# A change to a kernel

A Trainium2 kernel in raw Bass. Each change is traced through the code before it is run; then its result is given, and at the end why.

## The inputs

From the reference program:

~~~python
kernel_name = 'mk_macaron_d1_jaxref_r8_ea3fe9'
_drawn_inputs = setup_inputs
def setup_inputs(seed: int=0):
    np.random.seed(seed)
    _w = jnp.asarray
    def _L0_attn_setup():
        import jax, jax.numpy as jnp
        import numpy as np
        import math
        WINDOW = 64
        N_HEAD = 16
        key = jax.random.key(seed)
        ks = jax.random.split(key, 5)
        B, L, D = (2, 512, 128)
        s = 0.02
        return {'x': jax.random.normal(ks[0], (B, L, D), dtype=jnp.float32), 'Wq': jax.random.normal(ks[1], (D, D), dtype=jnp.float32) * s, 'bq': jnp.zeros((D,), jnp.float32), 'Wk': jax.random.normal(ks[2], (D, D), dtype=jnp.float32) * s, 'bk': jnp.zeros((D,), jnp.float32), 'Wv': jax.random.normal(ks[3], (D, D), dtype=jnp.float32) * s, 'bv': jnp.zeros((D,), jnp.float32), 'Wo': jax.random.normal(ks[4], (D, D), dtype=jnp.float32) * s, 'bo': jnp.zeros((D,), jnp.float32)}
    _L0_attn_in = _L0_attn_setup()
    def _L0_ffn_setup():
        import jax, jax.numpy as jnp
        import numpy as np
        B, L, D = (2, 128, 128)
        HID, E, K = (256, 8, 2)
        key = jax.random.key(seed)
        ks = jax.random.split(key, 4)
        std = 0.02
        return {'x': jax.random.normal(ks[0], (B, L, D), dtype=jnp.float32), 'router_scale': jnp.ones((D,), dtype=jnp.float32), 'router_w': jax.random.normal(ks[1], (D, E), dtype=jnp.float32) * std, 'gating_w': jax.random.normal(ks[2], (E, 2, HID, D), dtype=jnp.float32) * std, 'linear_w': jax.random.normal(ks[3], (E, HID, D), dtype=jnp.float32) * std, 'per_expert_scale': jnp.ones((E,), dtype=jnp.float32)}
    _L0_ffn_in = _L0_ffn_setup()
    _d = {'L0_attn_x': _L0_attn_in['x'], 'L0_attn_Wq': _L0_attn_in['Wq'], 'L0_attn_bq': _L0_attn_in['bq'], 'L0_attn_Wk': _L0_attn_in['Wk'], 'L0_attn_bk': _L0_attn_in['bk'], 'L0_attn_Wv': _L0_attn_in['Wv'], 'L0_attn_bv': _L0_attn_in['bv'], 'L0_attn_Wo': _L0_attn_in['Wo'], 'L0_attn_bo': _L0_attn_in['bo'], 'L0_ffn_router_scale': _L0_ffn_in['router_scale'], 'L0_ffn_router_w': _L0_ffn_in['router_w'], 'L0_ffn_gating_w': _L0_ffn_in['gating_w'], 'L0_ffn_linear_w': _L0_ffn_in['linear_w'], 'L0_ffn_per_expert_scale': _L0_ffn_in['per_expert_scale']}
    _x0 = _d['L0_attn_x']
    _d['L0_attn_x'] = jax.random.normal(jax.random.fold_in(jax.random.key(seed), 1), (16, 256, 128), dtype=_x0.dtype)
    del _x0
    return _d
def setup_inputs(seed=0):
    import zlib
    import numpy as np
    out = dict(_drawn_inputs(seed))
    spreads = {'L0_attn_bq': (0.0, 0.8),
     'L0_attn_bk': (0.0, 0.8),
     'L0_attn_bv': (0.0, 0.381),
     'L0_attn_bo': (0.0, 0.1),
     'L0_ffn_router_scale': (1.0, 0.6),
     'L0_ffn_per_expert_scale': (1.0, 0.6)}
    factors = {'L0_attn_Wq': 8.0,
     'L0_attn_Wk': 8.0,
     'L0_attn_Wv': 8.0,
     'L0_ffn_router_w': 8.0,
     'L0_ffn_gating_w': 8.0,
     'L0_ffn_linear_w': 8.0}
    for name, (base, spread) in spreads.items():
        noise = np.random.default_rng([zlib.crc32(name.encode()), seed]).standard_normal(out[name].shape)
        drawn = base * np.exp(spread * noise) if base else spread * noise
        out[name] = jnp.asarray(drawn.astype(out[name].dtype))
    for name, factor in factors.items():
        out[name] = (out[name] * factor).astype(out[name].dtype)
    return out
~~~

## The kernel

This version passes the check below. Parts that the changes do not touch are left out, as marked.

~~~python
from contextlib import ExitStack
import concourse.bass as bass
from concourse import mybir
F32 = mybir.dt.float32
I32 = mybir.dt.int32
U32 = mybir.dt.uint32
ALU = mybir.AluOpType
ACT = mybir.ActivationFunctionType
AX_X = mybir.AxisListType.X
P = 128
NSEQ, L, D = 16, 256, 128
T = NSEQ * L // P
TG = 4
GROUPS = T // TG
H, DH, W = 16, 8, 64
C = L // W
TS = L // P
ROWS32 = 32
# ... lines 19 to 26 stand in the diff
EW = GW + 2 * D
REGION = NSEQ * L + P
RING = 4
XRING = 2 * RING
SLOTS = -(-((NSEQ * L * TOPK + E * (P - 1)) // P) // XRING) * XRING
SPARE = SLOTS - NSEQ * L * TOPK // P + 1
ROWS = E * REGION + SPARE * P
FILLERS = E + SPARE
PARTS = 4
# ... lines 36 to 39 left out
def need(eng, sem, value):
    if not (isinstance(value, int) and value <= 0):
        eng.wait_ge(sem, value)
class Steps:
    def __init__(self, eng, sem):
        self.eng, self.sem, self.base, self.n = eng, sem, 0, 0
    def __call__(self, ins):
        self.n += 1
        ins.then_inc(self.sem, 1)
        self.eng.wait_ge(self.sem, self.base + self.n)
    def later(self, ins):
        self.n += 1
        ins.then_inc(self.sem, 1)
    def wait(self):
        self.eng.wait_ge(self.sem, self.base + self.n)
# ... lines 55 to 60 left out
def macaron(nc, x, wq, bq, wk, bk, wv, bv, wo, bo, rscale, rw, experts, pes, consts, picks, out):
# ... lines 62 to 66 left out
    with ExitStack() as ctx:
        def sb(name, shape, dt=F32):
            return ctx.enter_context(nc.sbuf_tensor(name, shape, dt))
        def sem(name):
            return ctx.enter_context(nc.semaphore(name))
        X = sb("X", [P, T, D])
        EXP = sb("EXP", [P, E * EW])
        WQ, WK, WV, WO = [sb(name, [P, D]) for name in ("WQ", "WK", "WV", "WO")]
        BQ, BK = sb("BQ", [P, 1]), sb("BK", [P, 1])
        BQS, TINY = sb("BQS", [P, 1]), sb("TINY", [P, 1])
        BV, BVB, BO = sb("BV", [P, 1]), sb("BVB", [P, P]), sb("BO", [P, D])
        RS, RW, RWS = sb("RS", [P, 1]), sb("RW", [P, E]), sb("RWS", [P, E])
# ... lines 79 to 82 left out
        for n in (P, P, P, HQ, E, E, E * (TG * GROUPS + 1), SLOTS * E, E * E, SLOTS, T, FILLERS):
            parts.append(CN[:, o:o + n])
            o += n
        IDN, BEFORE, ONES, HMASK, IOTA, REG0, KTH, SIOTA, TRI, SROW, TOKEN, FROW = parts
        PICKS = sb("PICKS", [P, picks.shape[1]])
# ... lines 88 to 95 stand in the diff
        PVS, RD, OS = sb("PVS", [P, HG, P]), sb("RD", [P, H]), sb("OS", [P, H, DH])
        CW = sb("CW", [P, T, TOPK])
        NHALF, REPS, EULER = sb("NHALF", [P, T]), sb("REPS", [P, T]), sb("EULER", [P, T])
        FILL = sb("FILL", [P, FILLERS, D + 1])
        ALL, LN, RT = [{m: sb(f"{m}_{which}", [P, n]) for m in ("mean", "var", "vareps", "rstd", "msq", "stok", "shift")}
                       for which, n in (("all", T), ("ln", TG), ("rt", TG))]
        BST, BSTR = sb("BST", [P, T // PARTS, 6]), sb("BSTR", [P, TG, 6])
        MSUM, MDIF, M2S = [sb(name, [P, T // PARTS]) for name in ("MSUM", "MDIF", "M2S")]
        XN = sb("XN", [P, TOPK, GROUPS, TG, D + 1])
        XNT = sb("XNT", [P, TG * P])
# ... lines 106 to 126 left out
        AV = [sb(f"AV{i}", [P, HID]) for i in range(2)]
        WG = [sb(f"WG{i}", [P, GW]) for i in range(2)]
        YO = sb("YO", [P, XRING, D])
        XA = sb("XA", [P, TG, D])
        XAT = sb("XAT", [P, L])
        PS = ctx.enter_context(nc.psum_tensor("PS", [P, 8, 512], F32))
        HPS = [PS[:, i, :] for i in range(2)]
        XTP = [PS[:, 2 + i, 0:P] for i in range(2)]
        YPS = [PS[:, 6 + i, 0:D] for i in range(2)]
        ABANK = [PS[:, i, :] for i in range(2)]
        BBANK = [PS[:, 2 + i, :] for i in range(HG)]
        M0, M1 = PS[:, 6, :], PS[:, 7, :]
        ROUTER = [PS[:, 4, :], PS[:, 5, :], PS[:, 6, :]]
        x_loaded = [sem(f"x_loaded{h}") for h in range(PARTS)]
# ... lines 141 to 143 left out
        dve_step, act_step, pool_step = sem("dve_step"), sem("act_step"), sem("pool_step")
        var_ready, rstd_ready, stok_ready = sem("var_ready"), sem("rstd_ready"), sem("stok_ready")
        diff_ready, exp_ready = sem("diff_ready"), sem("exp_ready")
        xn_ready, rt_done, xnt_ready = sem("xn_ready"), sem("rt_done"), sem("xnt_ready")
        lg_done, ind_ready, px_done = sem("lg_done"), sem("ind_ready"), sem("px_done")
        lg_used, px_used = sem("lg_used"), sem("px_used")
# ... lines 150 to 158 left out
        yg_in, yg_used = [[sem(f"{name}{c}") for c in range(TOPK)] for name in ("yg_in", "yg_used")]
        results_in, combined = [sem(f"results_in{g}") for g in range(GROUPS)], sem("combined")
        cw_ready, weighted = sem("cw_ready"), sem("weighted")
        fill_ready, xn2_ready = sem("fill_ready"), sem("xn2_ready")
        lnvar_ready, lnrstd_ready = sem("lnvar_ready"), sem("lnrstd_ready")
        lnshift_ready, bo_ready, bo_added = sem("lnshift_ready"), sem("bo_ready"), sem("bo_added")
# ... lines 165 to 171 stand in the diff
        p01_ready, p23_ready, pv_done, pvs_ready = sem("p01_ready"), sem("p23_ready"), sem("pv_done"), sem("pvs_ready")
        to_done, os_ready, res_done = sem("to_done"), sem("os_ready"), sem("res_done")
# ... lines 174 to 178 left out
        def group(i, ahead):
            g, r = divmod(i + ahead, TG)
            return g if r == 0 and 0 <= g < GROUPS else None
        def part_tiles(h):
            return slice(h * T // PARTS, (h + 1) * T // PARTS)
        def blk(t):
            return 0 <= t < T
        def seq(s):
# ... lines 187 to 192 stand in the diff
        @block.sync
        def _(sp):
            for h in range(PARTS):
                sp.dma_start(X[:, part_tiles(h), :], x_tiles[:, part_tiles(h), :]).then_inc(x_loaded[h], 16)
            for dst, src in ((CN, consts), (RS, rscale), (RW, rw), (PES, pes), (WQ, wq), (WK, wk), (WV, wv),
                             (BQ, bq), (BK, bk), (BV, bv), (BO, bo)):
                sp.dma_start(dst[:, :], src).then_inc(w_loaded, 16)
            sp.dma_start(WO[:, :], wo).then_inc(w_loaded, 16)
            sp.dma_start(PICKS[:, :], picks).then_inc(picks_loaded, 16)
            sp.dma_start(EXP[:, :], experts).then_inc(e_loaded, 16)
            sp.wait_ge(fill_ready, 1)
            sp.dma_start(xs[E * REGION:ROWS, :].rearrange("(n p) d -> p n d", p=P), FILL[:, E:, :]).then_inc(xs_zeroed, 16)
# ... lines 205 to 208 left out
            def ffn(ph):
                sp.wait_ge(tails_ready, ph + 1)
                for e in range(E):
                    r = row_at(row_regs[e], TAILI[0:1, e:e + 1], ROWS - P)
                    sp.dma_start(xs[bass.ds(r, P), :], FILL[:, e, :]).then_inc(tails_zeroed, 16)
                sp.wait_ge(table_ready, ph + 1)
                sp.wait_ge(tails_zeroed, 16 * E * (ph + 1))
                sp.wait_ge(xs_zeroed, 16)
                sp.wait_ge(scattered, 16 * TG * TOPK * GROUPS * (ph + 1))
                def load(i, r):
                    need(sp, ys_out[r], 16 * (i + SLOTS // XRING * ph))
                    row = row_at(row_regs[r], ROWI[0:1, bass.ds(i * XRING + r, 1)], ROWS - P)
                    sp.dma_start(XS[:, r, :], xs[bass.ds(row, P), :]).then_inc(xs_in[r], 16)
# ... lines 222 to 226 left out
                for r in range(XRING):
                    sp.wait_ge(ys_out[r], 16 * (SLOTS // XRING) * (ph + 1))
            def load_results(g, c):
                need(sp, yg_used[c], g)
                sp.dma_start(YG[:, c, :, :], ys_tiles[:, c, tiles(g), :]).then_inc(yg_in[c], 16)
# ... lines 232 to 246 stand in the diff
                for c in range(TOPK):
                    sp.dma_start(XN[:, c, g, :, 0:D], ys_tiles[:, c, tiles(g), :]).then_inc(results_in[g], 16)
            with sp.Fori(0, GROUPS - 1) as g:
                sp.wait_ge(combined, (g + 1) * TG)
                sp.dma_start(out_tiles[:, tiles(g), :], X[:, tiles(g), :]).then_inc(stored, 16)
            for h in range(2):
                t = (GROUPS - 1) * TG + h * TG // 2
                sp.wait_ge(combined, t + TG // 2)
                sp.dma_start(out_tiles[:, t:t + TG // 2, :], X[:, t:t + TG // 2, :]).then_inc(stored, 16)
            sp.wait_ge(stored, 16 * (GROUPS + 1))
        @block.gpsimd
        def _(pool):
            pool.memset(FILL[:, :, :], 0.0).then_inc(pool_consts, 1)
            step = Steps(pool, pool_step)
# ... lines 261 to 269 stand in the diff
                pool.tensor_tensor(rstd, st["vareps"][:, at], NHALF[:, 0:n], ALU.pow).then_inc(rstd_ready, 1)
                pool.wait_ge(rstd_ready, done + 1)
                step(pool.tensor_tensor(msq, rstd, rstd, ALU.mult))
                step(pool.tensor_tensor(msq, msq, st["var"][:, at], ALU.mult))
                step(pool.tensor_tensor(msq, msq, REPS[:, 0:n], ALU.add))
                pool.tensor_tensor(stok, msq, NHALF[:, 0:n], ALU.pow).then_inc(stok_ready, 1)
# ... lines 276 to 282 left out
            def send_tile(place, i):
                for c in range(TOPK):
                    pool.indirect_dma_start(xs, bass.IndirectOffsetOnAxis(ap=IDX[:, place, c, i:i + 1], axis=0),
                                            XN[:, c, place, i, :], None).then_inc(scattered, 16)
# ... lines 287 to 305 left out
            def mask_queries(s):
                pool.wait_ge(q_ready, s + 1)
                for a in range(TS):
                    t = s * TS + a
                    need(pool, r2_done, t - QRING + 1)
                    for h in range(2):
                        q = QS[:, s % 2, a * P + h * W:a * P + (h + 1) * W]
                        ins = pool.tensor_tensor(QM[:, t % QRING, h, :, :], q.unsqueeze(1).broadcast_to([P, HQ, W]),
                                                 HMASK.unsqueeze(2).broadcast_to([P, HQ, W]), ALU.mult)
# ... lines 315 to 320 stand in the diff
            def output_bias(g):
                pool.wait_ge(xa_ready, g + 1)
                pool.wait_ge(bo_ready, 1)
                pool.tensor_tensor(X[:, tiles(g), :], X[:, tiles(g), :],
                                   BO[:, :].unsqueeze(1).broadcast_to([P, TG, D]), ALU.add).then_inc(bo_added, 1)
            def scales_of(g):
                pool.wait_ge(var_ready, PARTS + g + 1)
                router_scales(RT, slice(0, TG), PARTS + g)
                pool.tensor_tensor(RT["shift"][:, :], RT["mean"][:, :], RT["rstd"][:, :], ALU.mult)\
                    .then_inc(shift_ready, 1)
            def attend(i):
                if i % TS == 0 and seq(i // TS + 1):
# ... lines 333 to 343 stand in the diff
                    send_tile(g, part)
                elif g == GROUPS - 1 and part == 0:
                    start_route(GROUPS + g)
                    for part in range(TG):
                        send_tile(g, part)
# ... lines 349 to 354 left out
        def _(pe):
            offsets = [pe.alloc_register(f"weight_offset{r}") for r in range(RING)]
            def transposes_of_router(k, place, bank):
                pe.wait_ge(xn_ready, TG * (k + 1))
                need(pe, xnt_ready, k)
                for i in range(TG):
                    ins = pe.transpose(bank[:, i * P:(i + 1) * P], XN[:, 0, place, i, 0:D], IDN)
                ins.then_inc(rt_done, 1)
            def logits(k, bank):
                need(pe, lg_used, k)
                pe.wait_ge(xnt_ready, k + 1)
                for i in range(TG):
                    ins = pe.matmul(bank[:, i * E:(i + 1) * E], XNT[:, i * P:(i + 1) * P], RWS[:, :],
                                    start=True, stop=True)
                ins.then_inc(lg_done, 1)
# ... lines 370 to 375 left out
            def ffn(ph):
# ... lines 377 to 383 left out
                def gates(s, r):
                    pe.wait_ge(xst_ready, b + s + 1)
                    pe.wait_ge(wg_ready, b + s + 1)
                    for c in range(GW // P):
                        ins = pe.matmul(HPS[r % 2][:, c * P:(c + 1) * P], WG[r % 2][:, c * P:(c + 1) * P],
                                        XST[r % 2][:, :], start=True, stop=True)
                    ins.then_inc(h_done, 1)
                def down(s, r):
# ... lines 392 to 396 left out
                    for c in range(2):
                        ins = pe.matmul(YPS[r % 2], AV[r % 2][:, c * P:(c + 1) * P],
                                        EXP[:, bass.ds(o + (GW + c * D), D)], start=(c == 0), stop=(c == 1))
                    ins.then_inc(y_done, 1)
                def step(i, r):
                    s = i * XRING + r
                    last = isinstance(s, int) and s == SLOTS - 1
                    if not last:
                        transpose_in(s + 1, (r + 1) % XRING, i + (r + 1) // XRING)
                    gates(s, r)
                    if not (isinstance(s, int) and s == 0):
                        down(s - 1, (r - 1) % XRING)
                    load_offset(s, r)
                    if last:
                        down(s, r)
# ... lines 412 to 418 left out
                    step(SLOTS // XRING - 1, r)
            def strip(a):
# ... lines 421 to 429 stand in the diff
                if t % TS == 0 and v // 2 == 0:
                    return pe.matmul(two_halves(ABANK[a % 2], v), queries(t, a, v), own_twice(t, a), start=True, stop=True)
                return pe.matmul(ABANK[a % 2][:, v * P:(v + 1) * P], queries(t, a, v), window(t, a, v), start=True, stop=True)
            def score_t(t, a, v):
                return pe.matmul(BBANK[a][:, v * P:(v + 1) * P], window(t, a, v), queries(t, a, v), start=(v == 0), stop=False,
                                 skip_group_check=True)
            def less_max(t, a, v):
                pick = KINDS + v if t % TS == 0 and v < 2 else v
# ... lines 438 to 484 stand in the diff
                    elif seq(s):
                        pe.wait_ge(v_ready, s + 1)
# ... lines 487 to 493 stand in the diff
                            ins = pe.matmul(M0[:, a * P:(a + 1) * P], XAT[:, a * P:(a + 1) * P], WV[:, :],
                                            start=True, stop=True)
                    if seq(s + 1):
                        if (s + 1) * TS % TG == 0:
                            pe.wait_ge(xa_ready, (s + 1) * TS // TG + 1)
                        for a in range(TS):
                            ins = pe.transpose(M0[:, L + a * P:L + (a + 1) * P], XA[:, (s + 1) * TS % TG + a, :], IDN)
                    if seq(s) or seq(s + 1):
                        ins.then_inc(vx_done, 1)
                elif seq(s):
                    pe.wait_ge(xat_ready, s + 1)
                    pe.matmul(M0[:, 0:L], WQ[:, :], XAT[:, :], start=True, stop=True)
                    pe.matmul(M0[:, L:2 * L], WK[:, :], XAT[:, :], start=True, stop=True).then_inc(qk_done, 1)
            def small_moves(i):
                for n in moved(i):
# ... lines 509 to 515 stand in the diff
                        ins = pe.matmul(M0[:, 2 * P:3 * P], MOP[(i - 1) % 2][:, 1, :], WO[:, :], start=True, stop=True)
                ins.then_inc(mt_done, 1)
            def to_tokens(t):
                pe.wait_ge(pvs_ready, t + 1)
                for b in range(HG):
# ... lines 521 to 541 stand in the diff
                pe.wait_ge(p23_ready, t + 1)
# ... lines 543 to 563 stand in the diff
                stage_bank_free(i)
                if blk(i):
                    need(pe, m01_ready, i + 1)
# ... lines 567 to 581 stand in the diff
            pe.matmul(M1[:, 0:D], BVB[:, :], WO[:, :], start=True, stop=True).then_inc(bvo_done, 1)
            rows_bank, logits_bank, prefixes_bank = ROUTER
# ... lines 584 to 601 left out
        def _(act):
            def router_rows(k, place, bank):
# ... lines 604 to 609 stand in the diff
                def rows(s, r):
                    act.wait_ge(xt_done, b + s + 1)
                    need(act, h_done, b + s - 1)
                    act.copy(XST[r % 2][:, :], XTP[r % 2]).then_inc(xst_ready, 1)
# ... lines 614 to 617 left out
                def step(s, r):
                    if not (isinstance(s, int) and s == SLOTS - 1):
                        rows(s + 1, r + 1)
                    gelu(s, r)
# ... lines 622 to 626 left out
                    for r in range(RING):
                        step(i * RING + r, r)
# ... lines 629 to 640 stand in the diff
                    if seq(s):
                        spread_values(s).then_inc(v_ready, 1)
                    if seq(s + 1):
                        act.copy(XAT[:, :], M0[:, L:2 * L]).then_inc(xat_ready, 1)
                elif seq(s):
                    act.wait_ge(qk_done, s + 1)
# ... lines 647 to 653 stand in the diff
                act.wait_ge(lnshift_ready, g + 1)
                for a in range(TG):
                    ins = normalised(XA[:, a, :], g * TG + a, LN, a)
                ins.then_inc(xa_ready, 1)
            def router_inputs(g):
                act.wait_ge(shift_ready, g + 1)
                act.wait_ge(scattered, 16 * TG * TOPK * GROUPS)
# ... lines 661 to 693 stand in the diff
            act.wait_ge(act_step, 3)
            act.wait_ge(vm_zeroed, 2)
            for i in range(-LEAD, T + TAIL):
# ... lines 697 to 699 left out
            for g in range(DIRECT, GROUPS):
                act.wait_ge(results_in[g], 16 * TOPK)
# ... lines 702 to 704 left out
        def _(dve):
# ... lines 706 to 710 left out
            def moments(st, at, sign=1.0, bst=BST):
                n = at.stop - at.start
                m0, q0, m1, q1 = (bst[:, 0:n, i] for i in (1, 2, 4, 5))
                step.wait()
                step.later(dve.tensor_tensor(MSUM[:, 0:n], m0, m1, ALU.add))
                step.later(dve.tensor_tensor(MDIF[:, 0:n], m0, m1, ALU.subtract))
                step(dve.tensor_tensor(M2S[:, 0:n], q0, q1, ALU.add))
                step.later(dve.tensor_scalar(st["mean"][:, at], MSUM[:, 0:n], 0.5 * sign, None, ALU.mult))
                step(dve.scalar_tensor_tensor(out=MDIF[:, 0:n], in0=MDIF[:, 0:n], scalar=0.25, in1=MDIF[:, 0:n],
                                              op0=ALU.mult, op1=ALU.mult))
                step(dve.scalar_tensor_tensor(out=st["var"][:, at], in0=M2S[:, 0:n], scalar=1.0 / D, in1=MDIF[:, 0:n],
                                              op0=ALU.mult, op1=ALU.add))
                return dve.tensor_scalar(st["vareps"][:, at], st["var"][:, at], LN_EPS, None, ALU.add)
# ... lines 724 to 734 left out
            def scale_logits(k, stok, bank):
                dve.wait_ge(lg_done, k + 1)
                dve.tensor_tensor(LGS[:, :, :], bank[:, 0:TG * E].rearrange("p (t e) -> p t e", e=E),
                                  stok.unsqueeze(2).broadcast_to([P, TG, E]), ALU.mult).then_inc(lg_used, 1)
# ... lines 739 to 741 left out
            def largest_two(g):
                for i in range(TG):
                    step.later(dve.max(TOP[:, i, :], LGS[:, i, :]))
                step.wait()
                dve.tensor_tensor(DL[:, tiles(g)], TOP[:, :, 1], TOP[:, :, 0], ALU.subtract).then_inc(diff_ready, 1)
                for i in range(TG):
                    step.later(dve.max_index(TIX[:, i, :], TOP[:, i, :], LGS[:, i, :]))
            def one_hot(g):
                step.wait()
                step(dve.tensor_copy(IXF[:, :, :], TIX[:, :, 0:TOPK].rearrange("p t c -> p c t")))
                for c in range(TOPK):
                    step.later(dve.tensor_tensor(OH[:, c, tiles(g), :], IOTA.unsqueeze(1).broadcast_to([P, TG, E]),
                                                 IXF[:, c, :].unsqueeze(2).broadcast_to([P, TG, E]), ALU.is_equal))
                step.wait()
                dve.tensor_tensor(IND[:, :, :], OH[:, 0, tiles(g), :], OH[:, 1, tiles(g), :], ALU.add).then_inc(ind_ready, 1)
            def take_prefixes(k, bank):
                dve.wait_ge(px_done, k + 1)
                dve.tensor_copy(PX[:, :, :], bank[:, 0:2 * TG * E].rearrange("p (t e) -> p t e", e=E)).then_inc(px_used, 1)
            def rows_in_regions(k, g, place):
                dve.wait_ge(px_used, k + 1)
                for i in range(TG):
                    step(dve.tensor_tensor(BT[:, i + 1, :], PX[:, TG + i, :], BT[:, i, :], ALU.add))
                step(dve.tensor_tensor(POSM[:, :, :], PX[:, 0:TG, :], BT[:, 0:TG, :], ALU.add))
                step.later(dve.tensor_copy(BT[:, 0, :], BT[:, TG, :]))
                for c in range(TOPK):
                    step.later(dve.tensor_tensor(OHP[:, c, :, :], OH[:, c, tiles(g), :], POSM[:, :, :], ALU.mult))
                step.wait()
                step(dve.tensor_reduce(ROWF[:, :, :], OHP[:, :, :, :], AX_X, ALU.add))
                dve.tensor_scalar(IDX[:, place, :, :], ROWF[:, :, :], 0.0, None, ALU.add).then_inc(idx_ready, 1)
# ... lines 771 to 810 left out
            def ffn(ph):
# ... lines 812 to 840 left out
                gate_columns(2, 2)
                ffn_round(0)
# ... lines 843 to 853 stand in the diff
            def input_stats(g, half):
                if half == 0:
                    need(dve, lnshift_ready, g)
                else:
                    dve.wait_ge(yg_used[TOPK - 1], g + 1)
                step.wait()
                for i in range(half * TG // 2, (half + 1) * TG // 2):
                    step.later(dve.bn_stats(BST[:, i, :], X[:, g * TG + i, :]))
# ... lines 862 to 864 left out
            def combine_last():
                def first_sums(g):
                    dve.wait_ge(results_in[g], 16 * TOPK)
# ... lines 868 to 879 left out
                    for i in range(TG):
                        weighted_sum(g * TG + i, XN[:, 1, g, i, 0:D], 1).then_inc(combined, 1)
# ... lines 882 to 910 stand in the diff
                    dve.wait_ge(bo_added, t // TG + 1)
                    dve.tensor_tensor(X[:, t, :], X[:, t, :], MOP[i % 2][:, 2, :], ALU.add).then_inc(res_done, 1)
                    if t % TG == 0:
# ... lines 914 to 924 stand in the diff
                    moments(RT, slice(0, TG), -1.0, BSTR).then_inc(var_ready, 1)
# ... lines 926 to 936 stand in the diff
            for b in MB:
                step.later(dve.memset(b[:, :].rearrange("p (a c) -> p a c", c=ROWS32)[:, :, KINDS:KINDS + 1], 1.0))
            def part_stats(h):
# ... lines 940 to 943 left out
                moments(ALL, tiles_of_part).then_inc(var_ready, 1)
            def first_rows(k):
                dve.wait_ge(rstd_ready, k * PARTS // GROUPS + 1)
                rows_of(k, k, k, ALL, lambda i: slice(k * TG + i, k * TG + i + 1))
            def first_route(k):
                dve.wait_ge(stok_ready, k * PARTS // GROUPS + 1)
                scale_logits(k, ALL["stok"][:, tiles(k)], ROUTER[1])
                dve.wait_ge(lg_used, k + 1)
# ... lines 952 to 959 left out
            dve.tensor_copy(BVB[:, :], BV[:, :].broadcast_to([P, P])).then_inc(bv_spread, 1)
# ... lines 961 to 982 left out
def kernel(L0_attn_x, L0_attn_Wq, L0_attn_bq, L0_attn_Wk, L0_attn_bk, L0_attn_Wv, L0_attn_bv, L0_attn_Wo,
# ... lines 984 to 988 left out
    def rows(v):
# ... lines 990 to 992 left out
    part, n_k = np.arange(P), TG * GROUPS + 1
# ... lines 994 to 1022 left out
~~~

## The check

Each version is built for the chip and then run in the instruction-level simulator with its race detector on. The run must end, and the outputs must be finite and agree with the reference within bounds. A version can fail by a data race, a semaphore race, a deadlock, NaN or inf, wrong values, a read of memory that it has not written, or a refusal by the build. The simulator fills memory that was never written with NaN and refuses most reads of bytes that still belong to an earlier tile.

## Change 1, to the kernel above

~~~diff
--- before.py
+++ after.py
@@ -19,8 +19,10 @@
 HG = P // ROWS32
 HQ = H // HG
 KINDS = 4
-QRING = 4
-LEAD, TAIL = 11, 10
+QRING = 6
+KRING = 3
+VW = 16
+LEAD, TAIL = 8, 8
 MASKED = -1e9
 E, HID, TOPK = 8, 256, 2
 GW = 2 * HID
@@ -88,8 +90,8 @@
         SEL = PICKS[:, 0:(KINDS + 2) * P].rearrange("p (v k) -> p v k", k=P)
         QS = sb("QS", [P, 2, L])
         QM = sb("QM", [P, QRING, 2, HQ, W])
-        K = sb("K", [P, 2, L])
-        VM = sb("VM", [P, 2, 3, H * ROWS32])
+        K = sb("K", [P, KRING, L])
+        VM = sb("VM", [P, KRING, H, 3, VW])
         MB = [sb(f"MB{i}", [P, P]) for i in range(2)]
         PT = [sb(f"PT{i}", [P, HG, KINDS * P]) for i in range(2)]
         MOP = [sb(f"MOP{i}", [P, 3, P]) for i in range(2)]
@@ -165,7 +167,7 @@
         shift_ready = sem("shift_ready")
         bv_spread, bvo_done = sem("bv_spread"), sem("bvo_done")
         xa_ready, vx_done, xat_ready, v_ready = sem("xa_ready"), sem("vx_done"), sem("xat_ready"), sem("v_ready")
-        vm_ready, vm_zeroed = [sem(f"vm_ready{i}") for i in range(2)], sem("vm_zeroed")
+        vm_ready, vm_zeroed = [sem(f"vm_ready{i}") for i in range(KRING)], sem("vm_zeroed")
         qk_done, q_ready, k_ready, qm_ready = sem("qk_done"), sem("q_ready"), sem("k_ready"), sem("qm_ready")
         s23_done, r2_done, r3_done = sem("s23_done"), sem("r2_done"), sem("r3_done")
         m23_ready, m01_ready, mt_done, mt_ready = sem("m23_ready"), sem("m01_ready"), sem("mt_done"), sem("mt_ready")
@@ -187,6 +189,8 @@
             return 0 <= s < NSEQ
         def two_halves(bank, v):
             return bank[:, v * P:(v + 1) * P].rearrange("p (a q) -> p a q", q=W)
+        def parts_divided(n):
+            return n + n // TS
         def moved(i):
             return [n for n, t in enumerate((i, i - 3, i - 4)) if blk(t)]
         block = ctx.enter_context(nc.Block())
@@ -232,15 +236,15 @@
             ffn(0)
             def middle_values(s):
                 sp.wait_ge(v_ready, s + 1)
-                sp.dma_start(VM[0:W, s % 2, 2, :], VM[W:P, s % 2, 0, :]).then_inc(vm_ready[s % 2], 16)
-                sp.dma_start(VM[W:P, s % 2, 2, :], VM[0:W, s % 2, 1, :]).then_inc(vm_ready[s % 2], 16)
+                sp.dma_start(VM[0:W, s % KRING, :, 2, :], VM[W:P, s % KRING, :, 0, :]).then_inc(vm_ready[s % KRING], 16)
+                sp.dma_start(VM[W:P, s % KRING, :, 2, :], VM[0:W, s % KRING, :, 1, :]).then_inc(vm_ready[s % KRING], 16)
             for c in range(TOPK):
                 load_results(0, c)
             for i in range(-LEAD, T):
-                for c, lag in enumerate((10, 8)):
-                    if (g := group(i, lag)) is not None and g + 1 < GROUPS:
+                if (g := group(i, 8)) is not None and g + 1 < GROUPS:
+                    for c in range(TOPK):
                         load_results(g + 1, c)
-                if i % TS == 1 and seq(i // TS + 1):
+                if i % TS == 0 and seq(i // TS + 1):
                     middle_values(i // TS + 1)
             ffn(1)
             for g in range(GROUPS):
@@ -261,9 +265,9 @@
             step.later(pool.memset(NHALF[:, :], -0.5))
             step.later(pool.memset(REPS[:, :], RMS_EPS))
             step(pool.memset(EULER[:, :], 2.718281828459045))
-            pool.memset(VM[:, :, :, :], 0.0).then_inc(vm_zeroed, 1)
+            pool.memset(VM[:, :, :, :, :], 0.0).then_inc(vm_zeroed, 1)
             pool.wait_ge(vm_zeroed, 1)
-            pool.memset(VM[:, :, :, :].rearrange("p s w (h c) -> p (s w h) c", c=ROWS32)[:, :, DH:DH + 1], 1.0)\
+            pool.memset(VM[:, :, :, :, :].rearrange("p s h w c -> p (s h w) c")[:, :, DH:DH + 1], 1.0)\
                 .then_inc(vm_zeroed, 1)
             def router_scales(st, at, done):
                 rstd, msq, stok, n = st["rstd"][:, at], st["msq"][:, at], st["stok"][:, at], at.stop - at.start
@@ -315,6 +319,7 @@
                     ins.then_inc(qm_ready, 1)
             def attention_scales(g):
                 pool.wait_ge(lnvar_ready, g + 1)
+                need(pool, xa_ready, g)
                 step(pool.tensor_tensor(LN["rstd"][:, :], LN["vareps"][:, :], NHALF[:, 0:TG], ALU.pow))
                 pool.tensor_tensor(LN["shift"][:, :], LN["mean"][:, :], LN["rstd"][:, :], ALU.mult)\
                     .then_inc(lnshift_ready, 1)
@@ -333,11 +338,11 @@
                     mask_queries(i // TS + 1)
                 if (g := group(i, 7)) is not None:
                     attention_scales(g)
-                if (g := group(i, 5)) is not None:
+                if (g := group(i, 3)) is not None:
                     output_bias(g)
                 if (g := group(i, -7)) is not None:
                     scales_of(g)
-                g, part = divmod(i - 13, TG)
+                g, part = divmod(i - 11, TG)
                 if 0 <= g < GROUPS - 1:
                     if part == 0:
                         start_route(GROUPS + g)
@@ -421,9 +426,9 @@
                 return slice(a * ROWS32, (a + 1) * ROWS32)
             def window(t, a, v):
                 first = max(t % TS * 2 + v // 2 - 1, 0) * W
-                return K[strip(a), t // TS % 2, first:first + 2 * W]
+                return K[strip(a), t // TS % KRING, first:first + 2 * W]
             def own_twice(t, a):
-                return K[strip(a), t // TS % 2, 0:W].unsqueeze(1).broadcast_to([ROWS32, 2, W])
+                return K[strip(a), t // TS % KRING, 0:W].unsqueeze(1).broadcast_to([ROWS32, 2, W])
             def queries(t, a, v):
                 return QM[strip(a), t % QRING, v // 2, v % 2 * 2:v % 2 * 2 + 2, :].rearrange("p h q -> p (h q)")
             def score(t, a, v):
@@ -438,47 +443,50 @@
                 return pe.matmul(BBANK[a][:, v * P:(v + 1) * P], SEL[strip(a), pick, :], MOP[t % 2][strip(a), 0, :], start=False, stop=True,
                                  skip_group_check=True)
             def round_one(i):
-                if blk(i):
-                    need(pe, p01_ready, i)
+                j = i - 1
+                if blk(j):
+                    need(pe, p01_ready, j)
                 if blk(i + 1):
                     pe.wait_ge(k_ready, (i + 1) // TS + 1)
                     pe.wait_ge(qm_ready, i + 2)
                     need(pe, m01_ready, i + 1)
                 for v in range(KINDS):
-                    if blk(i):
-                        score_t(i, 0, v)
-                        score_t(i, 1, v)
+                    if blk(j):
+                        score_t(j, 0, v)
+                        score_t(j, 1, v)
                     if blk(i + 1):
                         score(i + 1, 2, v)
                         ins = score(i + 1, 3, v)
                 if blk(i + 1):
                     ins.then_inc(s23_done, 1)
             def round_two(i):
-                if not blk(i):
+                j = i - 1
+                if not blk(j):
                     return
-                need(pe, p23_ready, i)
-                pe.wait_ge(mt_ready, i + 1)
+                need(pe, p23_ready, j)
+                pe.wait_ge(mt_ready, j + 1)
                 for v in range(KINDS):
-                    less_max(i, 0, v)
-                    less_max(i, 1, v)
-                    score_t(i, 2, v)
-                    ins = score_t(i, 3, v)
+                    less_max(j, 0, v)
+                    less_max(j, 1, v)
+                    score_t(j, 2, v)
+                    ins = score_t(j, 3, v)
                 ins.then_inc(r2_done, 1)
             def round_three(i):
-                if not (blk(i) or blk(i + 1)):
+                j = i - 1
+                if not (blk(j) or blk(i + 1)):
                     return
                 if blk(i + 1):
                     pe.wait_ge(m23_ready, i + 2)
                 for v in range(KINDS):
-                    if blk(i):
-                        less_max(i, 2, v)
-                        ins = less_max(i, 3, v)
+                    if blk(j):
+                        less_max(j, 2, v)
+                        ins = less_max(j, 3, v)
                     if blk(i + 1):
                         score(i + 1, 0, v)
                         ins = score(i + 1, 1, v)
                 ins.then_inc(r3_done, 1)
             def stage_bank_free(i):
-                s, odd = (i - 1) // TS + 1, (i - 1) % TS
+                s, odd = i // TS + 1, i % TS
                 if odd:
                     if seq(s + 1):
                         pe.wait_ge(xat_ready, s + 2)
@@ -487,7 +495,7 @@
                 elif seq(s):
                     pe.wait_ge(k_ready, s + 1)
             def stage(i):
-                s, odd = i // TS + 1, i % TS
+                s, odd = (i + 1) // TS + 1, (i + 1) % TS
                 if odd:
                     if seq(s):
                         for a in range(TS):
@@ -509,7 +517,7 @@
                     if n == 0:
                         ins = pe.transpose(M0[:, 0:P], MB[i % 2][:, :], IDN)
                     if n == 1:
-                        pe.wait_ge(os_ready, i - 2)
+                        pe.wait_ge(os_ready, parts_divided(i - 2))
                         ins = pe.transpose(M0[:, P:2 * P], OS[:, :, :].rearrange("p h v -> p (h v)"), IDN)
                     if n == 2:
                         pe.wait_ge(mt_ready, i)
@@ -521,21 +529,21 @@
                     ins = pe.transpose(M1[:, b * P:(b + 1) * P], PVS[:, b, :], IDN)
                 ins.then_inc(to_done, 1)
             def router_part(i):
-                if blk(i - 2) and any(group(i, -lag) is not None for lag in (9, 10, 12)):
-                    pe.wait_ge(os_ready, i - 1)
-                if (g := group(i, -9)) is not None:
+                if any(group(i, -lag) is not None for lag in (8, 9, 10)):
+                    pe.wait_ge(*((pvs_ready, i - 1) if blk(i - 2) else (os_ready, parts_divided(T))))
+                if (g := group(i, -8)) is not None:
                     pe.wait_ge(px_used, GROUPS + g)
                     transposes_of_router(GROUPS + g, g, M1)
+                if (g := group(i, -9)) is not None:
+                    logits(GROUPS + g, M1)
                 if (g := group(i, -10)) is not None:
-                    logits(GROUPS + g, M1)
-                if (g := group(i, -12)) is not None:
                     prefixes(GROUPS + g, M1)
             def router_part_used(i):
+                if (g := group(i, -8)) is not None:
+                    pe.wait_ge(xnt_ready, GROUPS + g + 1)
                 if (g := group(i, -9)) is not None:
-                    pe.wait_ge(xnt_ready, GROUPS + g + 1)
+                    pe.wait_ge(lg_used, GROUPS + g + 1)
                 if (g := group(i, -10)) is not None:
-                    pe.wait_ge(lg_used, GROUPS + g + 1)
-                if (g := group(i, -12)) is not None:
                     pe.wait_ge(px_used, GROUPS + g + 1)
             def values(t):
                 s, a = t // TS, t % TS
@@ -543,21 +551,13 @@
                 if a == 0:
                     pe.wait_ge(v_ready, s + 1)
                 else:
-                    pe.wait_ge(vm_ready[s % 2], 16 * 2 * (s // 2 + 1))
-                need(pe, os_ready, t)
-                router_part_used(t + 1)
+                    pe.wait_ge(vm_ready[s % KRING], 16 * 2 * (s // KRING + 1))
+                need(pe, os_ready, parts_divided(t))
                 for b in range(HG):
                     p = PT[t % 2][:, b, :].rearrange("p (r h q) -> p r h q", r=2, q=W)
-                    out = two_halves(M1, b)
-                    for r in (None,) if a == 0 else (0, 1):
-                        w = 0 if a == 0 else 2 if r == 0 else 1
-                        for h in range(HQ):
-                            o = (b * HQ + h) * ROWS32
-                            v = VM[:, s % 2, w, o:o + ROWS32]
-                            if r is None:
-                                ins = pe.matmul(out[strip(h), :, :], v, p[:, :, h, :], start=True, stop=True)
-                            else:
-                                ins = pe.matmul(out[strip(h), r, :], v, p[:, r, h, :], start=True, stop=True)
+                    for h in range(HQ):
+                        pair = VM[:, s % KRING, b * HQ + h, a:a + 2, :].rearrange("p w c -> p (w c)")
+                        ins = pe.matmul(two_halves(M1, b)[strip(h), :, :], pair, p[:, :, h, :], start=True, stop=True)
                 ins.then_inc(pv_done, 1)
             def attend(i):
                 round_one(i)
@@ -567,15 +567,16 @@
                 if moved(i):
                     small_moves(i)
                 if blk(i - 2):
-                    to_tokens(i - 2)
+                    values(i - 2)
+                round_two(i)
+                router_part(i)
+                round_three(i)
                 if moved(i):
                     pe.wait_ge(mt_ready, i + 1)
                 stage(i)
-                router_part(i)
-                round_two(i)
-                round_three(i)
-                if blk(i - 1):
-                    values(i - 1)
+                if blk(i - 2):
+                    router_part_used(i)
+                    to_tokens(i - 2)
             pe.wait_ge(w_loaded, 16 * WEIGHT_LOADS)
             pe.wait_ge(consts_set, 1)
             pe.wait_ge(bv_spread, 1)
@@ -604,6 +605,7 @@
                 act.wait_ge(rt_done, k + 1)
                 need(act, lg_done, k)
                 act.copy(XNT[:, :], bank).then_inc(xnt_ready, 1)
+            def second_rows(place):
                 act.copy(XN[:, 1, place, :, 0:D], XN[:, 0, place, :, 0:D]).then_inc(xn2_ready, 1)
             def ffn(ph):
                 b = SLOTS * ph
@@ -629,12 +631,12 @@
                 for s in range(SLOTS - RING, SLOTS):
                     step(s, s % RING)
             def spread_values(s):
-                to = VM[:, s % 2, 0:TS, :].rearrange("p a (x c) -> p (a x) c", c=ROWS32)[:, :, 0:DH]
-                return act.copy(to, M0[:, 0:L].rearrange("p (x v) -> p x v", v=DH))
+                to = VM[:, s % KRING, :, 0:TS, 0:DH]
+                return act.copy(to, M0[:, 0:L].rearrange("p (a x v) -> p x a v", a=TS, v=DH))
             def probabilities(t, half):
                 return act.activation(PT[t % 2][:, 2 * half:2 * half + 2, :], PS[:, 2 + 2 * half:4 + 2 * half, :], ACT.Exp)
             def stage(i):
-                s, odd = i // TS + 1, i % TS
+                s, odd = (i + 1) // TS + 1, (i + 1) % TS
                 if odd:
                     if seq(s) or seq(s + 1):
                         act.wait_ge(vx_done, s + 2)
@@ -647,7 +649,7 @@
                     need(act, qm_ready, TS * (s - 1))
                     act.activation(QS[:, s % 2, :], M0[:, 0:L], ACT.Identity, bias=BQS[:, :], scale=SCALE)\
                         .then_inc(q_ready, 1)
-                    act.activation(K[:, s % 2, :], M0[:, L:2 * L], ACT.Identity, bias=BK[:, :]).then_inc(k_ready, 1)
+                    act.activation(K[:, s % KRING, :], M0[:, L:2 * L], ACT.Identity, bias=BK[:, :]).then_inc(k_ready, 1)
             def normalised(dst, t, st, a):
                 return act.activation(dst, X[:, t, :], ACT.Identity, bias=st["shift"][:, a:a + 1], scale=st["rstd"][:, a:a + 1])
             def attention_rows(g):
@@ -661,33 +663,37 @@
                 for a in range(TG):
                     normalised(XN[:, 0, g, a, 0:D], g * TG + a, RT, a).then_inc(xn_ready, 1)
             def attend(i):
-                if blk(i - 1):
-                    act.wait_ge(r3_done, i + 1)
-                    probabilities(i - 1, 1).then_inc(p23_ready, 1)
-                if blk(i - 2):
-                    act.wait_ge(pv_done, i - 1)
-                    act.copy(PVS[:, :, :].rearrange("p b q -> p (b q)"), M1).then_inc(pvs_ready, 1)
                 if moved(i):
                     act.wait_ge(mt_done, i + 1)
                     need(act, res_done, i - 5)
                     parts = slice(moved(i)[0] * P, (moved(i)[-1] + 1) * P)
                     act.copy(MOP[i % 2][:, :, :].rearrange("p n q -> p (n q)")[:, parts], M0[:, parts]).then_inc(mt_ready, 1)
-                stage(i)
                 if (g := group(i, 5)) is not None:
                     attention_rows(g)
-                if (g := group(i, -9)) is not None:
-                    router_rows(GROUPS + g, g, M1)
                 if (g := group(i, -8)) is not None:
                     router_inputs(g)
-                if blk(i):
-                    act.wait_ge(r2_done, i + 1)
-                    probabilities(i, 0).then_inc(p01_ready, 1)
+                if (g := group(i, -9)) is not None:
+                    second_rows(g)
+                if blk(i - 2):
+                    act.wait_ge(pv_done, i - 1)
+                    act.copy(PVS[:, :, :].rearrange("p b q -> p (b q)"), M1).then_inc(pvs_ready, 1)
+                if blk(i - 1):
+                    act.wait_ge(r2_done, i)
+                    probabilities(i - 1, 0).then_inc(p01_ready, 1)
+                if (g := group(i, -8)) is not None:
+                    router_rows(GROUPS + g, g, M1)
+                if blk(i - 1):
+                    act.wait_ge(r3_done, i + 2)
+                    probabilities(i - 1, 1).then_inc(p23_ready, 1)
+                stage(i)
             act.wait_ge(w_loaded, 16 * WEIGHT_LOADS)
             act.mul(BQS[:, :], BQ[:, :], SCALE).then_inc(act_step, 1)
             act.wait_ge(act_step, 1)
             router_rows(0, 0, ROUTER[0])
+            second_rows(0)
             with act.Fori(1, GROUPS) as k:
                 router_rows(k, k, ROUTER[0])
+                second_rows(k)
             ffn(0)
             act.wait_ge(act_step, 2)
             act.activation(TINY[:, :], BQ[:, :], ACT.Exp).then_inc(act_step, 1)
@@ -843,11 +849,12 @@
                 with dve.Fori(1, SLOTS // XRING - 1) as i:
                     ffn_round(i)
                 ffn_round(SLOTS // XRING - 1)
-            def combine(g, c, half):
-                if half == 0:
-                    dve.wait_ge(yg_in[c], 16 * (g + 1))
+            def combine(g, c):
+                dve.wait_ge(yg_in[c], 16 * (g + 1))
                 step.wait()
-                for i in range(half * TG // 2, (half + 1) * TG // 2):
+                if c > 0:
+                    dve.wait_ge(yg_used[0], g + 1)
+                for i in range(TG):
                     last = i == TG - 1
                     weighted_sum(g * TG + i, YG[:, c, i, :], c).then_inc(yg_used[c] if last else dve_step, 1)
                     step.n += not last
@@ -882,29 +889,41 @@
             def maxima(t, first):
                 out = MB[t % 2][:, first * ROWS32:(first + 2) * ROWS32].rearrange("p (a c) -> p a c", a=2)[:, :, 0:KINDS]
                 return dve.tensor_reduce(out, PS[:, 0:2, :].rearrange("p a (v k) -> p a v k", k=P), AX_X, ALU.max, negate=True)
+            def divide(t):
+                dve.wait_ge(to_done, t + 1)
+                o = M1.rearrange("p (h c) -> p h c", c=ROWS32)
+                queries = ((slice(0, P), 0),) if t % TS == 0 else ((slice(0, W), VW), (slice(W, P), 0))
+                for rows, first in queries:
+                    step.later(dve.reciprocal(RD[rows, :], o[rows, :, first + DH]))
+                step.wait()
+                for rows, first in queries:
+                    dve.tensor_tensor(OS[rows, :, :], o[rows, :, first:first + DH],
+                                      RD[rows, :].unsqueeze(2).broadcast_to([rows.stop - rows.start, H, DH]), ALU.mult)                        .then_inc(os_ready, 1)
             def attend(i):
                 if blk(i):
                     dve.wait_ge(r3_done, i + 1)
                     maxima(i, 0).then_inc(m01_ready, 1)
-                for n, lag in enumerate((11, 10, 9, 8)):
-                    if (g := group(i, lag)) is not None:
-                        combine(g, *divmod(n, 2))
+                if blk(i - 3):
+                    divide(i - 3)
+                if (g := group(i, 8)) is not None:
+                    combine(g, 0)
+                if (g := group(i, 7)) is not None:
+                    input_stats(g, 0)
+                if (g := group(i, -10)) is not None:
+                    dve.wait_ge(lg_used, GROUPS + g + 1)
+                    largest_two(g)
                 if (g := group(i, -11)) is not None:
-                    one_hot(g)
+                    rows_in_regions(GROUPS + g, g, g)
                 if blk(i + 1):
                     dve.wait_ge(s23_done, i + 2)
                     maxima(i + 1, 2).then_inc(m23_ready, 1)
-                if blk(i - 2):
-                    dve.wait_ge(to_done, i - 1)
-                    o = M1.rearrange("p (h c) -> p h c", c=ROWS32)
-                    step(dve.reciprocal(RD[:, :], o[:, :, DH]))
-                    dve.tensor_tensor(OS[:, :, :], o[:, :, 0:DH], RD[:, :].unsqueeze(2).broadcast_to([P, H, DH]),
-                                      ALU.mult).then_inc(os_ready, 1)
+                if (g := group(i, 8)) is not None:
+                    combine(g, 1)
+                if (g := group(i, 7)) is not None:
+                    input_stats(g, 1)
+                    moments(LN, slice(0, TG), -1.0).then_inc(lnvar_ready, 1)
                 if (g := group(i, -10)) is not None:
-                    dve.wait_ge(stok_ready, PARTS + g + 1)
-                    scale_logits(GROUPS + g, RT["stok"][:, :], M1)
-                if (g := group(i, -12)) is not None:
-                    take_prefixes(GROUPS + g, M1)
+                    one_hot(g)
                 if blk(i - 4):
                     t = i - 4
                     dve.wait_ge(mt_ready, i + 1)
@@ -914,11 +933,6 @@
                         need(dve, var_ready, PARTS + t // TG)
                     dve.wait_ge(res_done, t + 1)
                     step.later(dve.bn_stats(BSTR[:, t % TG, :], X[:, t, :]))
-                for half, lag in enumerate((8, 7)):
-                    if (g := group(i, lag)) is not None:
-                        input_stats(g, half)
-                        if half:
-                            moments(LN, slice(0, TG), -1.0).then_inc(lnvar_ready, 1)
                 if (g := group(i, -7)) is not None:
                     need(dve, shift_ready, g)
                     need(dve, xn_ready, TG * (GROUPS + g))
@@ -926,11 +940,11 @@
                 if (g := group(i, -8)) is not None:
                     dve.wait_ge(scattered, 16 * TG * TOPK * GROUPS)
                     row_ids(g, g)
+                if (g := group(i, -9)) is not None:
+                    dve.wait_ge(stok_ready, PARTS + g + 1)
+                    scale_logits(GROUPS + g, RT["stok"][:, :], M1)
                 if (g := group(i, -10)) is not None:
-                    dve.wait_ge(lg_used, GROUPS + g + 1)
-                    largest_two(g)
-                if (g := group(i, -13)) is not None:
-                    rows_in_regions(GROUPS + g, g, g)
+                    take_prefixes(GROUPS + g, M1)
             for b in MB:
                 step.later(dve.memset(b[:, :], 0.0))
             step.wait()
~~~

### Trace

1. Hunks in order.
 - QRING 4→6, new KRING=3 and VW=16, LEAD/TAIL 11/10→8/8.
 - K becomes [P,3,256], VM [P,3,16,3,16], three `vm_ready`.
 - `parts_divided(n)=n+n//2` is added for `os_ready`.
 - SP: middle copies and result loads move.
 - Pool: memset of VM, a `xa_ready` wait, output bias lag 5→3, sends i-13→i-11.
 - PE: transposed scores run one trip later (j=i-1), `stage` one trip earlier, `values` at i-2, router lags 8/9/10, one matmul per head on M1.
 - ACT: reordered trip, `second_rows` split off.
 - DVE: `combine` per c, new `divide(t)`, statistics and routing moved.

2. Space. QM grows 8192→12288 bytes, K 2048→3072, VM shrinks 12288→9216. Net +2048 bytes per partition; no total can be formed, and growth is small.

3. Value layout. Does `spread_values` still match? The target `VM[:, s % KRING, :, 0:TS, 0:DH]` is [P,16,2,8]; the source "p (a x v) -> p x a v" is [P,16,2,8]. Same order. Columns 8..15 come from Pool's zeros and the ones at DH; ACT waits `vm_zeroed` 2 first. The middle DMAs copy all 16 columns of windows 0 and 1 after `v_ready`, so nothing unwritten is read.

4. The new matmul. `a:a+2` gives 32 stationary columns. For a=0 these are windows 0,1, and `divide` takes first=0, window 0, for all 128 rows, as the removed `w = 0` did. For a=1 they are windows 1,2: rows 0:64 take first=16 (window 2), rows 64:128 take first=0 (window 1), matching the removed `2 if r == 0 else 1`. Output is strip(h), 32 partitions in one quadrant, 128 columns in one bank, start=True with no accumulation. After the transpose, column b*128+h*32+c matches "p (h c)" with c=32.

5. `divide` operands: PSUM plus SBUF RD, both starting at partition 0 or 64, output on the same rows. One PSUM tensor input each, as the Trainium skill's PSUM page requires. Reciprocals precede `step.wait()`, so RD is complete before use.

6. `os_ready` counts: even tile 1, odd tile 2. After tiles 0..n-1: n=1→1, n=2→3, n=32→48, equal to `parts_divided`. Both increments come from DVE in program order, so a wait cannot be met by the wrong ones.

7. OS reuse: `divide(t+1)` waits for `to_tokens(t+1)`, which PE issues at trip t+3 after `small_moves(t+3)` transposed OS of t. The Trainium skill's TensorE page says matmuls complete in program order, so the overwrite is behind the read.

8. M1 in a middle trip, i=16: `values(14)` waits `os_ready` for tiles to 13, so DVE's reads are finished. ACT copies to PVS. `router_part(16)` waits `pvs_ready` 15, then transposes. `router_part_used(16)` waits `xnt_ready`, then `to_tokens(14)`. Trip 17 closes by `lg_used`, trip 18 by `px_used`. Ordered.

9. Tail, group 6 at 32/33/34. At 34 `blk(32)` is false, so PE waits `os_ready` 48; DVE reaches `divide(31)` at 34 after `to_done` 32 from PE trip 33. Group 7 uses 36, 37, 38, routing at 39, the last trip with TAIL=8. There `router_part_used` is not called: `logits` itself waits `xnt_ready`. The body of `prefixes` is left out; IND is produced after `largest_two` waited `lg_used`, so a wait for IND in it would order the bank.

10. r3_done runs on trips -1..32, count i+2 after trip i. DVE at i waits i+1, round three of i-1, scores of tile i. ACT at i waits i+2, less_max of tile i-1. At i=32 ACT waits 34, which trip 32 supplies through blk(31).

11. Transposed score banks. Round one waits `p01_ready` j, round two `p23_ready` j and `mt_ready` j+1: each previous exponential has finished. r2_done is i after trip i, as ACT waits. PT slot of tile i-1 last served `values(i-3)` at PE trip i-1, before that r2_done.

12. MOP: tile i-2's last less_max is round three of PE trip i-1. ACT refills that slot at i after `mt_done` i+1, which PE issues later. `res_done` i-5 covers DVE's read.

13. QM, tile 2m+3: Pool waits r2_done 2m-2, so tile 2m-3 (six earlier) has finished round two; round three of that tile reads only SEL and MOP. PE needs tile 2m+2 at trip 2m+1, Pool makes it at 2m. K: sequence m+1 is written at ACT trip 2m-1 after `qk_done`; the displaced m-2 was last read at PE trip 2m-2. Two slots would collide with tile 2m-1; three do not.

14. VM: sequence m+1 is written at ACT trip 2m after `vx_done`; displaced tile 2m-3 was read by `values` at PE trip 2m-1, which also waited both middle DMAs. `vm_ready[s%3]` at 32*(s//3+1): the next DMAs on that semaphore start after `v_ready` s+4, behind the wait.

15. M0: `stage(i)` waits `mt_ready` i+1 and `stage_bank_free(i+1)` uses indices of stage i. XA group g+1 is written at ACT 4g-1; last read is PE stage 4g-2, already awaited through `vx_done`.

16. Same-engine read in `second_rows(g)`: XN row 0 was written at trip 4g+8; `router_rows` waited `rt_done`, whose transposes waited `xn_ready`. Covered. Column D is not copied.

17. `combine(g,1)` waits `yg_used[0]`, closing the last add of c=0. `input_stats` half 0 takes tiles 0,1 under `step.wait()`, half 1 waits `yg_used[1]`. LN scales are guarded by the new `need(pool, xa_ready, g)`.

18. Deadlock on a router trip? At i%4==2 PE waits IND from `one_hot`, placed after `maxima(i+1,2)`, which needs only round_one(i), earlier on PE. At i%4==1 `scale_logits` needs `stok_ready` from Pool two trips before. SP waits `yg_used[1]` at 4g-8 before its middle copy; PE needs that copy five trips later. The tail send of group 7 falls on i=39. No cycle.

19. No fault is found. The riskiest access is M1 shared by values, router and divide; `pe.wait_ge(pvs_ready...)`, `router_part_used(i)` and `need(pe, os_ready, parts_divided(t))` close it. The forecast is a pass, with residual doubt in the omitted lines.

Verdict before the run: it passes the check (chance of passing: 82 in 100).

### Result

The version passed the check. It also gave the right result on a Trainium2 chip.

## Why change 1 passed

A near version failed with a data race:

~~~text
RaceCondition: Single-core race (core 0)
WRITE(rstd_ln) without proper synchronization with prior op READ(rstd_ln) which is Activation instruction #164, but this WRITE is only synchronized with Activation instructions through #162.
Prior Instruction I-6360 : ACT Activation wait:S[lnshift_ready]>=1 out=[dt.float32@XA_set:[[512, 128], [1, 128]]] in=[dt.float32@X_set:[[4096, 128], [1, 128]], dt.float32@shift_ln_set:[[4, 128], [1, 1]], dt.float32@rstd_ln_set:[[4, 128], [1, 1]], 0] func=ActivationFunctionType.Identity 
[cut]
~~~

From that version to this one:

~~~diff
--- before.py
+++ after.py
@@ -320,4 +320,5 @@
             def attention_scales(g):
                 pool.wait_ge(lnvar_ready, g + 1)
+                need(pool, xa_ready, g)
                 step(pool.tensor_tensor(LN["rstd"][:, :], LN["vareps"][:, :], NHALF[:, 0:TG], ALU.pow))
                 pool.tensor_tensor(LN["shift"][:, :], LN["mean"][:, :], LN["rstd"][:, :], ALU.mult)\
~~~

The place that could most easily break is the reuse of the LN scales. `attention_rows(g)` on ACT reads `LN["rstd"]` and `LN["shift"]`; `attention_scales(g + 1)` on Pool overwrites them. Before the change, Pool ran `output_bias(g)`, with `pool.wait_ge(xa_ready, g + 1)`, at trip 4g-5, and `attention_scales(g + 1)` at 4g-3, so the bias wait ordered the overwrite. The change moves the bias to lag 3: also trip 4g-3, but after the scales. That wait no longer comes first.

For the first refill, `attention_scales(1)`, the other path does not replace it: `lnvar_ready` comes from DVE, whose `input_stats` waits `lnshift_ready`, which Pool raises before ACT has read.

`need(pool, xa_ready, g)` restores the order, since `xa_ready` is raised by the last activation of `attention_rows`. It cannot stall for ever: scales of g run at trip 4g-7, rows of g-1 at 4g-9.

The near version lacks only that line. Its message reports a WRITE of `rstd_ln` against an ACT read that waits `lnshift_ready>=1`, which fits `attention_rows(0)`; the writer is likely `attention_scales(1)`, as its instruction is cut. The deciding rule comes from code and message: a producer refilling a single buffer must wait for its last reader on the other engine.

The trace in hindsight. The forecast was right. Step 17 decided it, briefly: "LN scales are guarded by the new `need(pool, xa_ready, g)`". It does not say that moving `output_bias` from lag 5 to 3 took the old guard away; step 1 only lists that move, and step 19 ranks M1 as riskiest instead. Step 9 rests in part on the omitted body of `prefixes`, and says so conditionally; the pass leaves no fault seen there in the run, and the chip's right result agrees.

To carry over. When a block that holds a semaphore wait moves later on an engine, list the later writes on that engine which relied on that wait, and check that each single-buffered tile still waits for its last reader.
